# A change to a kernel

A Trainium2 kernel in raw Bass. Each change is traced through the code before it is run; then its result is given, and at the end why.

## The inputs

From the reference program:

~~~python
kernel_name = 'mk_flamingo_gated_d1_seqx_r4_7771a1'
~~~

The reference program's inputs, by name, type and shape:

~~~text
x: float32 [4, 1024, 256]
ctx_1024: float32 [4, 154, 256]
g_xattn: float32 [1]
g_ffn: float32 [1]
L0_xattn_Wq: float32 [256, 256]
L0_xattn_bq: float32 [256]
L0_xattn_Wk: float32 [256, 256]
L0_xattn_bk: float32 [256]
L0_xattn_Wv: float32 [256, 256]
L0_xattn_bv: float32 [256]
L0_xattn_Wo: float32 [256, 256]
L0_xattn_bo: float32 [256]
L0_ffn_w_fc: float32 [1024, 256]
L0_ffn_b_fc: float32 [1024]
L0_ffn_w_proj: float32 [256, 1024]
L0_ffn_b_proj: float32 [256]
~~~

## The kernel

This version passes the check below. Parts that the changes do not touch are left out, as marked.

~~~python
from contextlib import ExitStack
import concourse.bass as bass
from concourse import mybir
ALU = mybir.AluOpType
ACT = mybir.ActivationFunctionType
AX = mybir.AxisListType
F32 = mybir.dt.float32
BF16 = mybir.dt.bfloat16
I32 = mybir.dt.int32
P = 128
EXPONENT = 0x7F800000
TINY = 2.0 ** -126
ROUND_F32 = 1.5 * 2.0 ** 20
MASKED = -1.0e11
EPS = 1e-5
def build(nc, x, ctx_in, g_xattn, g_ffn, Wq, bq, Wk, bk, Wv, bv, Wo, bo, w_fc, b_fc, w_proj, b_proj, out):
    B, S, D = x.shape
    CTX = ctx_in.shape[1]
    HID = w_fc.shape[0]
    BLK = 32
    HEADS, DH = 16, 16
    KC = D // P
    XB, HB = D // BLK, HID // BLK
    HC = HID // P
    T = S // P
    GT = 4
    NG = T // GT
# ... lines 28 to 36 left out
    UNITS = [(rb, list(range(HG))) for rb in range(RB - 1)] + [(RB - 1, [0, 1]), (RB - 1, [2, 3])]
    NU = len(UNITS)
    KEYS = [min(32 * (rb + 1), CTX) for rb, _ in UNITS]
    SCORES = [(rb, par) for rb in range(RB) for par in range(2)]
    NS = len(SCORES)
# ... lines 42 to 44 left out
    with ExitStack() as stack:
        def sb(name, shape, dt=F32):
            return stack.enter_context(nc.sbuf_tensor(name, shape, dt))
        def ps(name, shape, dt=F32):
            return stack.enter_context(nc.psum_tensor(name, shape, dt))
        def sem(name):
            return stack.enter_context(nc.semaphore(name))
        ident_b = sb("ident_b", [P, P], BF16)
        ident_f = sb("ident_f", [P, P])
        fold = sb("fold", [P, 32])
# ... lines 55 to 67 left out
        tanh_g = sb("tanh_g", [P, 2])
# ... lines 69 to 78 left out
        wfcT = sb("wfcT", [P, KC, HID], BF16)
        wprojT = sb("wprojT", [P, HC, D], BF16)
# ... lines 81 to 99 left out
        mask_rden = sb("mask_rden", [P, 4, 4])
        outs = sb("outs", [P, 4, 4, DH])
# ... lines 102 to 108 stand in the diff
        rstd = sb("rstd", [P, GT])
        mr = sb("mr", [P, GT])
        shift = sb("shift", [P, GT])
        xn = sb("xn", [P, GT, D])
        x_amax = sb("x_amax", [P, GT, XB])
        x_exp = sb("x_exp", [P, GT, XB])
        x_magic = sb("x_magic", [P, GT, XB])
        xq = sb("xq", [P, GT, D], BF16)
        xqT = sb("xqT", [P, GT, KC, P], BF16)
        h = sb("h", [P, 4, HID])
        h_amax = sb("h_amax", [P, 2, HB])
        h_exp = sb("h_exp", [P, 2, HB])
        h_magic = sb("h_magic", [P, 2, HB])
# ... lines 122 to 133 stand in the diff
        x_in = [sem(f"x_in{g}") for g in range(NG)]
        stored = [sem(f"stored{g}") for g in range(NG)]
# ... lines 136 to 139 left out
        w_amax_done, w_exp_done, w_magic_done, w_added, wq_done, wT_tr, wT_sb = (
            sem(n) for n in ("w_amax_done", "w_exp_done", "w_magic_done", "w_added", "wq_done", "wT_tr", "wT_sb"))
# ... lines 142 to 146 left out
        score_mm, max_done, probs_done, pT_tr, pT_sb, pv_mm, rden_done, mrden_done, outs_done, oT_mm, oT_sb = (
# ... lines 148 to 150 left out
        x1_done, bn_done, mv_done, rstd_step, rstd_done, xn_done = (
            sem(n) for n in ("x1_done", "bn_done", "mv_done", "rstd_step", "rstd_done", "xn_done"))
        x_amax_done, x_exp_done, x_magic_done, x_added, xq_done, xT_tr, xT_sb = (
            sem(n) for n in ("x_amax_done", "x_exp_done", "x_magic_done", "x_added", "xq_done", "xT_tr", "xT_sb"))
        fc_mm, gelu_done, h_amax_done, h_exp_done, h_magic_done, h_added, hq_done, hT_tr, hT_sb, y_mm = (
            sem(n) for n in ("fc_mm", "gelu_done", "h_amax_done", "h_exp_done", "h_magic_done", "h_added",
                             "hq_done", "hT_tr", "hT_sb", "y_mm"))
        y_free = sem("y_free")
        x_groups = x.rearrange("b (g n p) d -> (b g) p n d", p=P, g=NG)
        out_groups = out.rearrange("b (g n p) d -> (b g) p n d", p=P, g=NG)
        def group_of(view, b, g):
            return view[bass.ds(NG * b + g, 1), :, :, :].rearrange("o p n d -> (o p) n d")
# ... lines 163 to 166 left out
        def _(sp):
            def load_attention(b, later):
                if later:
                    sp.wait_ge(rowsn_done, b)
                    sp.wait_ge(ctxT_tr, b)
                sp.dma_start(ctx0[:, :], batch_rows(ctx_in, b, 0, P)).then_inc(ctx_rows_in, 16)
                sp.dma_start(ctx1[:, :], batch_rows(ctx_in, b, P, R1)).then_inc(ctx_rows_in, 16)
                sp.dma_start(rows0[:, :], batch_rows(x, b, FIRST, P)).then_inc(rows_in, 16)
# ... lines 175 to 185 stand in the diff
            sp.dma_start(wv_sb[:, :, :], Wv.rearrange("(c p) n -> p c n", p=P)).then_inc(weights_in, 16)
            sp.dma_start(wo_sb[:, :, :], Wo.rearrange("(c p) n -> p c n", p=P)).then_inc(weights_in, 16)
            load_x(0, 0, False)
            sp.dma_start(wproj_raw[:, :, :], w_proj.rearrange("(c p) k -> p c k", p=P)).then_inc(wproj_in, 16)
            load_x(0, 1, False)
# ... lines 191 to 202 stand in the diff
                nc.gpsimd.memset(a[:, :], 0.0).then_inc(zeroed, 1)
            nc.gpsimd.memset(rowsT[:, :, :], 0.0).then_inc(zeroed, 1)
# ... lines 205 to 221 left out
            def att_rstd(b):
                pool.wait_ge(a_mv_done, 2 * b + 2)
                nc.gpsimd.tensor_tensor(a_ve[:, :], a_mv[:, :, 1], eps[:, 0:2], ALU.add).then_inc(a_rstd_step, 1)
# ... lines 225 to 227 left out
                nc.gpsimd.tensor_tensor(a_mr[:, :], a_mv[:, :, 0], a_rstd[:, :], ALU.mult).then_inc(a_rstd_step, 1)
                pool.wait_ge(a_rstd_step, 3 * b + 3)
# ... lines 230 to 245 stand in the diff
                pool.wait_ge(mv_done, n + 1)
                nc.gpsimd.tensor_tensor(ve[:, :], mv[:, :, 1], eps[:, :], ALU.add).then_inc(rstd_step, 1)
# ... lines 248 to 250 left out
                nc.gpsimd.tensor_tensor(mr[:, :], mv[:, :, 0], rstd[:, :], ALU.mult).then_inc(rstd_step, 1)
# ... lines 252 to 261 left out
            pool.wait_ge(bias_split, 3)
            nc.gpsimd.tensor_tensor(bias_rest[:, 1, :], bias_rest[:, 0, :], bias_hi[:, 1, :], ALU.subtract)\
# ... lines 264 to 281 stand in the diff
                else:
                    pe.wait_ge(resa_done, b)
                for c in range(KC):
# ... lines 285 to 295 stand in the diff
                for c in range(KC):
                    for k in range(KC):
# ... lines 298 to 309 stand in the diff
                for k in range(KC):
# ... lines 311 to 316 stand in the diff
                    mean = att_b[64 * (hg % 2):64 * (hg % 2) + 64, hg // 2:hg // 2 + 1]
# ... lines 318 to 323 stand in the diff
                i.then_inc(resm_mm, 1)
            def scores(b, s):
                rb, par = SCORES[s]
                n, keys, bank = NS * b + s, BKEYS[rb], score_ps[par]
# ... lines 328 to 334 left out
                part = slice(64 * par, 64 * par + 64)
# ... lines 336 to 342 left out
            def turn_probs(b, u):
                rb, gs = UNITS[u]
# ... lines 345 to 349 left out
                for i, hg in enumerate(gs):
                    at = prob_at(rb, hg)
# ... lines 352 to 354 left out
                    if keys > P:
                        last = tr(att_a[0:keys - P, (2 + i) * P:(3 + i) * P], probs[:, at + P:at + keys],
                                  ident_f[:, :])
                last.then_inc(pT_tr, 1)
            def weigh_values(b, u):
# ... lines 360 to 367 stand in the diff
                              start=True, stop=(keys <= P))
                    if keys > P:
                        last = mm(att_b[:, i * (VG + 1):(i + 1) * (VG + 1)], probsT[0:keys - P, 2 + i, :],
                                  v1[:, hg, :], start=False, stop=True)
                last.then_inc(pv_mm, 1)
# ... lines 373 to 381 stand in the diff
                pe.wait_ge(oT_sb, NU * b + NU)
                for t in range(2):
                    first = R1 + P * t
                    for c in range(KC):
                        last = mm(att_a[:, t * D:(t + 1) * D], attT[:, c, first:first + P], wo_sb[:, c, :],
                                  start=(c == 0), stop=(c == KC - 1))
                last.then_inc(resa_mm, 1)
            def turn_x(b, g):
# ... lines 390 to 396 stand in the diff
                if t % GT == 0:
                    pe.wait_ge(xT_sb, NG * b + t // GT + 1)
                for s in range(2):
                    if not (first and t == 0):
                        pe.wait_ge(gelu_done, 2 * n - 1 + s)
                    cols = slice(s * HALF, (s + 1) * HALF)
                    mm(fc_ps[s][:, :], ones_b[:, :], bias3[:, cols], start=True, stop=False)
                    for c in range(KC):
                        last = mm(fc_ps[s][:, :], xqT[:, t % GT, c, :], wfcT[:, c, cols], start=False,
                                  stop=(c == KC - 1))
                    last.then_inc(fc_mm, 1)
# ... lines 408 to 414 stand in the diff
                pe.wait_ge(y_free, n + 1)
                mm(y_ps[:, 0:D], ones_b[:, :], bias3[:, HID:HID + D], start=True, stop=False)
                pe.wait_ge(hT_sb, n + 1)
                for c in range(HC):
# ... lines 419 to 468 stand in the diff
            body(B - 1, False)
        @block.scalar
        def _(act):
            run = nc.scalar.activation
            def norm_rows(b):
                act.wait_ge(rows_in, 32 * b + 32)
                act.wait_ge(a_rstd_done, b + 1)
                run(rowsn0[:, :], rows0[:, :], ACT.Identity, bias=a_shift[:, 0:1], scale=a_rstd[:, 0:1])
                run(rowsn1[:, :], rows1[:, :], ACT.Identity, bias=a_shift[0:R1, 1:2], scale=a_rstd[0:R1, 1:2])\
                    .then_inc(rowsn_done, 1)
            def copy_ctxT(b):
                act.wait_ge(ctxT_tr, b + 1)
                run(ctxT[:, :, :], att_a[:, 0:KC * CTX], ACT.Copy).then_inc(ctxT_sb, 1)
            def copy_kT(b):
                act.wait_ge(k_mm, b + 1)
                for c in range(KC):
                    last = run(kT[:, c, :], att_a[:, c * CTX:(c + 1) * CTX], ACT.Identity, bias=bk_sb[:, c:c + 1])
                last.then_inc(kT_sb, 1)
            def copy_qT(b):
                act.wait_ge(q_mm, b + 1)
                for c in range(KC):
                    last = run(qT[:, c, :], att_b[:, c * ROWS:(c + 1) * ROWS], ACT.Identity, bias=bq_sb[:, c:c + 1])
                last.then_inc(qT_sb, 1)
# ... lines 492 to 500 left out
            def copy_probsT(b, u):
# ... lines 502 to 508 left out
            def norm_x(b, g):
                act.wait_ge(rstd_done, NG * b + g + 1)
                for t in range(GT):
                    last = run(xn[:, t, :], xt[:, g, t, :], ACT.Identity, bias=shift[:, t:t + 1],
                               scale=rstd[:, t:t + 1])
# ... lines 514 to 520 stand in the diff
                    act.wait_ge(fc_mm, 2 * n + s + 1)
# ... lines 522 to 552 stand in the diff
            act.dma_start(bv_rows[:, :], bv[None, :].broadcast_to([P, D])).then_inc(small_in, 16)
            act.dma_start(bo_rows[:, :], bo[None, :].broadcast_to([P, D])).then_inc(small_in, 16)
            act.dma_start(gates[:, 0:1], g_xattn[None, :].broadcast_to([P, 1])).then_inc(small_in, 16)
            act.dma_start(gates[:, 1:2], g_ffn[None, :].broadcast_to([P, 1])).then_inc(small_in, 16)
# ... lines 557 to 570 left out
            for r, (need, part) in enumerate(((1, bias_hi[:, 0, :]), (3, bias_hi[:, 1, :]), (4, bias_rest[:, 1, :]))):
                act.wait_ge(bias_split, need)
                run(bias3[32 * r:32 * r + 1, 0:HID].rearrange("a (w k) -> a w k", k=HB),
                    part[:, 0:HID].rearrange("a (k w) -> a w k", w=BLK), ACT.Copy)
# ... lines 575 to 584 stand in the diff
            for u in range(NU):
                copy_probsT(0, u)
            with act.Fori(0, B - 1) as b:
# ... lines 588 to 590 left out
        def _(dve):
            tt, ts, red = nc.vector.tensor_tensor, nc.vector.tensor_scalar, nc.vector.tensor_reduce
            def att_stats(b):
                dve.wait_ge(rows_in, 32 * b + 32)
                nc.vector.bn_stats(a_bn[:, 0, :], rows0[:, :]).then_inc(a_bn_done, 1)
                nc.vector.bn_stats(a_bn[0:R1, 1, :], rows1[:, :]).then_inc(a_bn_done, 1)
                dve.drain()
                nc.vector.bn_aggr(a_mv[:, 0, :], a_bn[:, 0, :]).then_inc(a_mv_done, 1)
                nc.vector.bn_aggr(a_mv[0:R1, 1, :], a_bn[0:R1, 1, :]).then_inc(a_mv_done, 1)
            def copy_rowsT(b):
                dve.wait_ge(rowsT_tr, b + 1)
                nc.vector.tensor_copy(rowsT[:, :, 0:CTX],
                                      att_b[:, 0:KC * ROWS].rearrange("p (c r) -> p c r", c=KC)[:, :, 0:CTX])\
                    .then_inc(rowsT_sb, 1)
            def spread_q(b):
                dve.wait_ge(qT_sb, b + 1)
                for c in range(KC):
                    q = qT[:, c, :].rearrange("p (o n r) -> p o n r", o=1, r=32)
                    last = tt(qdiag[:, c, :, :, :].rearrange("p n j r -> p j n r"), q.broadcast_to([P, 4, RB, 32]),
                              query_mask[:, :, None, None].broadcast_to([P, 4, RB, 32]), ALU.mult)
                last.then_inc(q_sb, 1)
            def copy_v(b):
                dve.wait_ge(v_mm, b + 1)
                tt(v0[:, :, 0:VG], att_a[:, 0:D].rearrange("p (g n) -> p g n", g=HG),
                   bv_rows[:, :].rearrange("p (g n) -> p g n", g=HG), ALU.add)
                tt(v1[:, :, 0:VG], att_a[0:R1, D:2 * D].rearrange("p (g n) -> p g n", g=HG),
                   bv_rows[0:R1, :].rearrange("p (g n) -> p g n", g=HG), ALU.add).then_inc(v_sb, 1)
            def spread_mean(b):
                dve.wait_ge(mean_mm, b + 1)
                nc.vector.tensor_copy(attT[:, :, 0:P], att_b[:, 0:KC, None].broadcast_to([P, KC, P]))\
                    .then_inc(mean_sb, 1)
            def mean_residual(b, later):
                dve.wait_ge(resm_mm, b + 1)
                if later:
                    dve.wait_ge(x1_done, NG * b)
                nc.vector.scalar_tensor_tensor(out=res_mean[:, :], in0=att_a[:, 0:D], scalar=tanh_g[:, 0:1],
                                               in1=gated_bo[:, :], op0=ALU.mult, op1=ALU.add).then_inc(resm_done, 1)
            def max_scores(b, s):
                rb, par = SCORES[s]
                keys = BKEYS[rb]
                dve.wait_ge(score_mm, NS * b + s + 1)
                red(neg_max[:, rb, par, :], score_ps[par][:, 0:2 * keys].rearrange("p (g k) -> p g k", k=keys),
                    AX.X, ALU.max, negate=True).then_inc(max_done, 1)
            def weigh_outs(b, u):
# ... lines 635 to 640 left out
                tt(mask_rden[:, 0:gs, :], head_mask[:, None, :].broadcast_to([P, gs, 4]),
                   rden[:, 0:gs, None].broadcast_to([P, gs, 4]), ALU.mult).then_inc(mrden_done, 1)
                dve.wait_ge(mrden_done, n + 1)
                tt(outs[:, 0:gs, :, :], pv[:, :, 0:VG].rearrange("p g (j d) -> p g j d", j=4),
                   mask_rden[:, 0:gs, :, None].broadcast_to([P, gs, 4, DH]), ALU.mult).then_inc(outs_done, 1)
            def copy_oT(b, u):
                rb, gs = UNITS[u]
# ... lines 648 to 655 stand in the diff
                nc.vector.scalar_tensor_tensor(out=res_att[:, :, :], in0=att_a[:, :].rearrange("p (t d) -> p t d", t=2),
                                               scalar=tanh_g[:, 0:1],
                                               in1=gated_bo[:, None, :].broadcast_to([P, 2, D]),
                                               op0=ALU.mult, op1=ALU.add).then_inc(resa_done, 1)
            def stats_x(b, g):
                n = NG * b + g
                dve.wait_ge(x1_done, n + 1)
                for t in range(GT):
                    nc.vector.bn_stats(bn[:, t, :], xt[:, g, t, :]).then_inc(bn_done, 1)
                dve.drain()
# ... lines 666 to 672 stand in the diff
                    apply_absolute_value=True).then_inc(x_amax_done, 1)
                dve.wait_ge(x_amax_done, n + 1)
                ts(x_exp[:, :, :].bitcast(I32), x_amax[:, :, :].bitcast(I32), EXPONENT, None, ALU.bitwise_and)\
# ... lines 676 to 743 stand in the diff
            dve.wait_ge(mask_step, 1)
            dve.wait_ge(const_done, 5)
            for q in range(4):
                part = slice(32 * q, 32 * q + 32)
# ... lines 748 to 764 left out
            for i, loaded in enumerate(((wfc_in, 64), (wproj_in, 16))):
                dve.wait_ge(*loaded)
                n, k = (HC, XB) if i == 0 else (KC, HB)
                red(w_amax[:, i, :].rearrange("p (c k) -> p c k", k=k), raw[i], AX.X, ALU.max,
                    apply_absolute_value=True).then_inc(w_amax_done, 1)
# ... lines 770 to 773 left out
                ts(w_magic[:, i, :], w_exp[:, i, :], TINY, ROUND_F32, ALU.max, ALU.mult).then_inc(w_magic_done, 1)
                dve.wait_ge(w_magic_done, i + 1)
                magic = w_magic[:, i, :].rearrange("p (c o k) -> p c o k", c=n, o=1).broadcast_to([P, n, BLK, k])
                summed = h[:, 2 * i:2 * i + 2, :].rearrange("p a f -> p (a f)").rearrange("p (c w k) -> p c w k", c=n, k=k)
                quant = hq[:, 2 * i:2 * i + 2, :].rearrange("p a f -> p (a f)").rearrange("p (c w k) -> p c w k", c=n, k=k)
                tt(summed, raw[i].rearrange("p c k w -> p c w k"), magic, ALU.add).then_inc(w_added, 1)
# ... lines 780 to 788 stand in the diff
            body(B - 1, False)
# ... lines 790 to 792 left out
def kernel(**inputs):
# ... lines 794 to 798 left out
    for name in _INS:
        a = np.ascontiguousarray(inputs[name])
        arrays[f"in_{name}"] = a
        args.append(nc.dram_tensor(f"in_{name}", a.shape, mybir.dt.from_np(a.dtype), kind="ExternalInput").ap())
    x = inputs["x"]
    args.append(nc.dram_tensor("out_0", x.shape, mybir.dt.from_np(x.dtype), kind="ExternalOutput").ap())
    build(nc, *args)
    return run_bass_kernel_spmd(nc, [arrays], core_ids=[0]).results[0]["out_0"]
~~~

## The check

Each version is built for the chip and then run in the instruction-level simulator with its race detector on. The run must end, and the outputs must be finite and agree with the reference within bounds. A version can fail by a data race, a semaphore race, a deadlock, NaN or inf, wrong values, a read of memory that it has not written, or a refusal by the build. The simulator fills memory that was never written with NaN and refuses most reads of bytes that still belong to an earlier tile.

## Change 1, to the kernel above

~~~diff
--- before.py
+++ after.py
@@ -102,7 +102,9 @@
         attT = sb("attT", [P, KC, P + ROWS])
         res_mean = sb("res_mean", [P, D])
         res_att = sb("res_att", [P, 2, D])
+        xin = sb("xin", [P, NG, GT, D])
         xt = sb("xt", [P, NG, GT, D])
+        result = sb("result", [P, NG, GT, D])
         bn = sb("bn", [P, GT, 6])
         mv = sb("mv", [P, GT, 2])
         ve = sb("ve", [P, GT])
@@ -122,12 +124,14 @@
         hq = sb("hq", [P, 4, HID], BF16)
         hqT = sb("hqT", [P, 2, HC, P], BF16)
         fc_ps = [ps(f"fc_ps{i}", [P, HALF]) for i in range(2)]
-        hT_ps = [ps(f"hT_ps{i}", [P, HC, P], BF16) for i in range(2)]
+        hT_ps = ps("hT_ps", [P, HC, P], BF16)
         y_ps = ps("y_ps", [P, 512])
-        xT_ps = ps("xT_ps", [P, GT, KC, P], BF16)
+        xT_ps = ps("xT_ps", [P, HC, P], BF16)
         att_a = ps("att_a", [P, 512])
         att_b = ps("att_b", [P, 512])
+        oT_ps = ps("oT_ps", [P, KC, 32])
         score_ps = [att_a, att_b]
+        w_ps = [hT_ps, xT_ps]
         rows_in, ctx_rows_in = sem("rows_in"), sem("ctx_rows_in")
         weights_in, wfc_in, wproj_in, small_in, bias_in = (
             sem(n) for n in ("weights_in", "wfc_in", "wproj_in", "small_in", "bias_in"))
@@ -175,11 +179,11 @@
                 sp.dma_start(rows1[:, :], batch_rows(x, b, FIRST + P, R1)).then_inc(rows_in, 16)
             def load_x(b, g, later):
                 if later:
-                    sp.wait_ge(stored[g], 16 * b)
-                sp.dma_start(xt[:, g, :, :], group_of(x_groups, b, g)).then_inc(x_in[g], 16)
+                    sp.wait_ge(x1_done, NG * (b - 1) + g + 1)
+                sp.dma_start(xin[:, g, :, :], group_of(x_groups, b, g)).then_inc(x_in[g], 16)
             def store(b, g):
                 sp.wait_ge(y_free, 1 + T * b + GT * (g + 1))
-                sp.dma_start(group_of(out_groups, b, g), xt[:, g, :, :]).then_inc(stored[g], 16)
+                sp.dma_start(group_of(out_groups, b, g), result[:, g, :, :]).then_inc(stored[g], 16)
             load_attention(0, False)
             sp.dma_start(wk_sb[:, :, :], Wk.rearrange("(c p) n -> p c n", p=P)).then_inc(weights_in, 16)
             sp.dma_start(wq_sb[:, :, :], Wq.rearrange("(c p) n -> p c n", p=P)).then_inc(weights_in, 16)
@@ -191,12 +195,13 @@
             with sp.Fori(0, B - 1) as b:
                 load_attention(b + 1, True)
                 for g in range(NG):
+                    load_x(b + 1, g, True)
+                for g in range(NG):
                     store(b, g)
-                    load_x(b + 1, g, True)
             for g in range(NG):
                 store(B - 1, g)
             for g in range(NG):
-                sp.wait_ge(stored[g], 16 * B)
+                sp.wait_ge(stored[g], 16 * B + 16)
         @block.gpsimd
         def _(pool):
             for a in (ident_b, ident_f, first_causal, bias3):
@@ -230,16 +235,18 @@
                 nc.gpsimd.tensor_tensor(a_shift[:, :], a_mr[:, :], minus_one[:, 0:2], ALU.mult).then_inc(a_rstd_done, 1)
             def add_residual(b, g):
                 pool.wait_ge(x_in[g], 16 * b + 16)
+                if not (isinstance(b, int) and b == 0):
+                    pool.wait_ge(y_free, T * (b - 1) + GT * (g + 1) + 1)
                 if g == 0:
                     pool.wait_ge(resm_done, b + 1)
-                    nc.gpsimd.tensor_tensor(xt[:, g, :, :], xt[:, g, :, :],
+                    nc.gpsimd.tensor_tensor(xt[:, g, :, :], xin[:, g, :, :],
                                             res_mean[:, None, :].broadcast_to([P, GT, D]), ALU.add)\
                         .then_inc(x1_done, 1)
                 else:
-                    nc.gpsimd.tensor_tensor(xt[:, g, 0:2, :], xt[:, g, 0:2, :],
+                    nc.gpsimd.tensor_tensor(xt[:, g, 0:2, :], xin[:, g, 0:2, :],
                                             res_mean[:, None, :].broadcast_to([P, 2, D]), ALU.add)
                     pool.wait_ge(resa_done, b + 1)
-                    nc.gpsimd.tensor_tensor(xt[:, g, 2:4, :], xt[:, g, 2:4, :], res_att[:, :, :], ALU.add)\
+                    nc.gpsimd.tensor_tensor(xt[:, g, 2:4, :], xin[:, g, 2:4, :], res_att[:, :, :], ALU.add)\
                         .then_inc(x1_done, 1)
             def ffn_rstd(b, g):
                 n = NG * b + g
@@ -264,18 +271,18 @@
                 .then_inc(bias_split, 1)
             add_residual(0, 0)
             ffn_rstd(0, 0)
+            add_residual(0, 1)
             with pool.Fori(0, B - 1) as b:
-                add_residual(b, 1)
+                att_rstd(b + 1)
                 ffn_rstd(b, 1)
-                att_rstd(b + 1)
                 add_residual(b + 1, 0)
                 ffn_rstd(b + 1, 0)
-            add_residual(B - 1, 1)
+                add_residual(b + 1, 1)
             ffn_rstd(B - 1, 1)
         @block.tensor
         def _(pe):
             mm, tr = nc.tensor.matmul, nc.tensor.transpose
-            def att_project(b):
+            def turn_ctx(b):
                 pe.wait_ge(ctx_rows_in, 32 * b + 32)
                 if isinstance(b, int) and b == 0:
                     pe.wait_ge(const_done, 2)
@@ -285,11 +292,13 @@
                     tr(att_a[:, c * CTX:c * CTX + P], ctx0[:, c * P:(c + 1) * P], ident_f[:, :])
                     i = tr(att_a[:, c * CTX + P:(c + 1) * CTX], ctx1[:, c * P:(c + 1) * P], ident_f[0:R1, 0:R1])
                 i.then_inc(ctxT_tr, 1)
+            def turn_rows(b):
                 pe.wait_ge(rowsn_done, b + 1)
                 for c in range(KC):
                     tr(att_b[:, c * ROWS:c * ROWS + P], rowsn0[:, c * P:(c + 1) * P], ident_f[:, :])
                     i = tr(att_b[:, c * ROWS + P:c * ROWS + CTX], rowsn1[:, c * P:(c + 1) * P], ident_f[0:R1, 0:R1])
                 i.then_inc(rowsT_tr, 1)
+            def project_k(b):
                 pe.wait_ge(ctxT_sb, b + 1)
                 if isinstance(b, int) and b == 0:
                     pe.wait_ge(weights_in, 64)
@@ -298,12 +307,14 @@
                         i = mm(att_a[:, c * CTX:(c + 1) * CTX], wk_sb[:, k, c * P:(c + 1) * P], ctxT[:, k, :],
                                start=(k == 0), stop=(k == KC - 1))
                 i.then_inc(k_mm, 1)
+            def project_q(b):
                 pe.wait_ge(rowsT_sb, b + 1)
                 for c in range(KC):
                     for k in range(KC):
                         i = mm(att_b[:, c * ROWS:(c + 1) * ROWS], wq_sb[:, k, c * P:(c + 1) * P], rowsT[:, k, :],
                                start=(k == 0), stop=(k == KC - 1))
                 i.then_inc(q_mm, 1)
+            def project_v(b):
                 pe.wait_ge(kT_sb, b + 1)
                 for k in range(KC):
                     mm(att_a[:, 0:D], ctxT[:, k, 0:P], wv_sb[:, k, :], start=(k == 0), stop=(k == KC - 1))
@@ -311,6 +322,7 @@
                     i = mm(att_a[0:R1, D:2 * D], ctxT[:, k, P:CTX], wv_sb[:, k, :], start=(k == 0),
                            stop=(k == KC - 1))
                 i.then_inc(v_mm, 1)
+            def mean_values(b):
                 pe.wait_ge(qT_sb, b + 1)
                 pe.wait_ge(v_sb, b + 1)
                 for hg in range(HG):
@@ -318,6 +330,7 @@
                     mm(mean, v0[:, hg, 0:VG], inv_ctx[:, :], start=True, stop=False)
                     i = mm(mean, v1[:, hg, 0:VG], inv_ctx[0:R1, :], start=False, stop=True)
                 i.then_inc(mean_mm, 1)
+            def project_mean(b):
                 pe.wait_ge(mean_sb, b + 1)
                 for c in range(KC):
                     i = mm(att_a[:, 0:D], attT[:, c, 0:P], wo_sb[:, c, :], start=(c == 0), stop=(c == KC - 1))
@@ -360,8 +373,6 @@
                 rb, gs = UNITS[u]
                 n, keys = NU * b + u, KEYS[u]
                 pe.wait_ge(pT_sb, n + 1)
-                if u >= 1:
-                    pe.wait_ge(oT_sb, n)
                 for i, hg in enumerate(gs):
                     k = min(keys, P)
                     last = mm(att_b[:, i * (VG + 1):(i + 1) * (VG + 1)], probsT[0:k, i, :], v0[0:k, hg, :],
@@ -373,9 +384,11 @@
             def turn_outs(b, u):
                 rb, gs = UNITS[u]
                 pe.wait_ge(outs_done, NU * b + u + 1)
+                if u >= 1:
+                    pe.wait_ge(oT_sb, NU * b + u)
                 for i, hg in enumerate(gs):
                     part = slice(64 * (hg % 2), 64 * (hg % 2) + 64)
-                    last = mm(att_b[part, 384 + 32 * (hg // 2):416 + 32 * (hg // 2)], outs[:, i, :, :], fold[:, :],
+                    last = mm(oT_ps[part, hg // 2, :], outs[:, i, :, :], fold[:, :],
                               start=True, stop=True)
                 last.then_inc(oT_mm, 1)
             def project_attention(b):
@@ -390,7 +403,7 @@
                 pe.wait_ge(xq_done, NG * b + g + 1)
                 for t in range(GT):
                     for c in range(KC):
-                        last = tr(xT_ps[:, t, c, :], xq[:, t, c * P:(c + 1) * P], ident_b[:, :])
+                        last = tr(xT_ps[:, KC * t + c, :], xq[:, t, c * P:(c + 1) * P], ident_b[:, :])
                 last.then_inc(xT_tr, 1)
             def fc(b, t, first):
                 n = T * b + t
@@ -408,7 +421,7 @@
             def turn_h(b, t):
                 pe.wait_ge(hq_done, T * b + t + 1)
                 for c in range(HC):
-                    last = tr(hT_ps[t % 2][:, c, :], hq[:, t % 4, c * P:(c + 1) * P], ident_b[:, :])
+                    last = tr(hT_ps[:, c, :], hq[:, t % 4, c * P:(c + 1) * P], ident_b[:, :])
                 last.then_inc(hT_tr, 1)
             def proj(b, t):
                 n = T * b + t
@@ -419,50 +432,87 @@
                     last = mm(y_ps[:, 0:D], hqT[:, t % 2, c, :], wprojT[:, c, :], start=False, stop=(c == HC - 1))
                 last.then_inc(y_mm, 1)
             def body(b, more):
-                fc(b, 2, False); fc(b, 3, False)
-                turn_h(b, 0); turn_h(b, 1); proj(b, 0); proj(b, 1)
-                turn_x(b, 1)
-                if more:
-                    att_project(b + 1)
-                fc(b, 4, False); fc(b, 5, False)
-                if more:
-                    for s in range(NS):
-                        scores(b + 1, s)
-                turn_h(b, 2); turn_h(b, 3); proj(b, 2); proj(b, 3)
-                fc(b, 6, False); fc(b, 7, False)
-                if more:
-                    for u in range(3):
-                        turn_probs(b + 1, u); weigh_values(b + 1, u); turn_outs(b + 1, u)
-                turn_h(b, 4); turn_h(b, 5); proj(b, 4); proj(b, 5)
-                if more:
-                    turn_x(b + 1, 0)
-                    fc(b + 1, 0, False); fc(b + 1, 1, False)
-                    for u in range(3, NU):
-                        turn_probs(b + 1, u); weigh_values(b + 1, u); turn_outs(b + 1, u)
-                    project_attention(b + 1)
-                turn_h(b, 6); turn_h(b, 7); proj(b, 6); proj(b, 7)
-            att_project(0)
+                for k in range(T):
+                    turn_h(b, k)
+                    if k == 0 and more:
+                        turn_ctx(b + 1)
+                    if k == 1 and more:
+                        project_q(b + 1)
+                    if k == 3 and more:
+                        scores(b + 1, 0); scores(b + 1, 1)
+                    if k == 4 and more:
+                        scores(b + 1, 4); scores(b + 1, 5)
+                    if k == 5 and more:
+                        turn_probs(b + 1, 0)
+                    if k == 6 and more:
+                        weigh_values(b + 1, 1); turn_probs(b + 1, 2)
+                    if k == 7 and more:
+                        turn_outs(b + 1, 3); weigh_values(b + 1, 4); turn_probs(b + 1, 5)
+                    if k + 2 < T:
+                        fc(b, k + 2, False)
+                    elif more:
+                        fc(b + 1, k + 2 - T, False)
+                    if k == 0 and more:
+                        project_k(b + 1)
+                    if k == 1 and more:
+                        project_v(b + 1)
+                    if k == 2 and more:
+                        mean_values(b + 1)
+                    if k == 3 and more:
+                        scores(b + 1, 2)
+                    if k == 4 and more:
+                        scores(b + 1, 6); scores(b + 1, 7)
+                    if k == 5 and more:
+                        weigh_values(b + 1, 0); turn_probs(b + 1, 1)
+                    if k == 6 and more:
+                        turn_outs(b + 1, 1); weigh_values(b + 1, 2); turn_probs(b + 1, 3)
+                    if k == 7 and more:
+                        turn_outs(b + 1, 4); weigh_values(b + 1, 5)
+                    proj(b, k)
+                    if k == 0 and more:
+                        turn_rows(b + 1)
+                    if k == 1:
+                        turn_x(b, 1)
+                    if k == 2 and more:
+                        project_mean(b + 1)
+                    if k == 3 and more:
+                        scores(b + 1, 3)
+                    if k == 4 and more:
+                        scores(b + 1, 8); scores(b + 1, 9)
+                    if k == 5 and more:
+                        turn_x(b + 1, 0)
+                        turn_outs(b + 1, 0)
+                    if k == 6 and more:
+                        turn_outs(b + 1, 2); weigh_values(b + 1, 3); turn_probs(b + 1, 4)
+                    if k == 7 and more:
+                        turn_outs(b + 1, 5)
+                        project_attention(b + 1)
+            turn_ctx(0); turn_rows(0); project_k(0); project_q(0); project_v(0); mean_values(0); project_mean(0)
             pe.wait_ge(masks_done, 1)
             for s in range(NS):
                 scores(0, s)
             for k in range(2):
                 pe.wait_ge(wq_done, 1)
                 for c in range(HC):
-                    last = tr(hT_ps[k][:, c, :], hq[:, c // 4, (c % 4) * D + k * P:(c % 4) * D + (k + 1) * P],
+                    last = tr(w_ps[k][:, c, :], hq[:, c // 4, (c % 4) * D + k * P:(c % 4) * D + (k + 1) * P],
                               ident_b[:, :])
                 last.then_inc(wT_tr, 1)
             for k in range(2):
                 pe.wait_ge(wq_done, 2)
                 pe.wait_ge(wT_sb, k + 1)
                 for c in range(HC):
-                    last = tr(hT_ps[k][:, c, :], hq[:, 2 + k, c * P:(c + 1) * P], ident_b[:, :])
+                    last = tr(w_ps[k][:, c, :], hq[:, 2 + k, c * P:(c + 1) * P], ident_b[:, :])
                 last.then_inc(wT_tr, 1)
+            pe.wait_ge(wT_sb, 4)
             turn_x(0, 0)
             pe.wait_ge(bias3_done, 3)
-            pe.wait_ge(wT_sb, 4)
             fc(0, 0, True); fc(0, 1, True)
+            turn_probs(0, 0)
             for u in range(NU):
-                turn_probs(0, u); weigh_values(0, u); turn_outs(0, u)
+                weigh_values(0, u)
+                if u + 1 < NU:
+                    turn_probs(0, u + 1)
+                turn_outs(0, u)
             project_attention(0)
             with pe.Fori(0, B - 1) as b:
                 body(b, True)
@@ -514,7 +564,7 @@
                 last.then_inc(xn_done, 1)
             def copy_xT(b, g):
                 act.wait_ge(xT_tr, NG * b + g + 1)
-                run(xqT[:, :, :, :], xT_ps[:, :, :, :], ACT.Copy).then_inc(xT_sb, 1)
+                run(xqT[:, :, :, :], xT_ps[:, :, :], ACT.Copy).then_inc(xT_sb, 1)
             def gelu(b, t):
                 n = T * b + t
                 for s in range(2):
@@ -522,31 +572,44 @@
                     run(h[:, t % 4, s * HALF:(s + 1) * HALF], fc_ps[s][:, :], ACT.Gelu).then_inc(gelu_done, 1)
             def copy_hT(b, t):
                 act.wait_ge(hT_tr, T * b + t + 1)
-                run(hqT[:, t % 2, :, :], hT_ps[t % 2][:, :, :], ACT.Copy).then_inc(hT_sb, 1)
+                run(hqT[:, t % 2, :, :], hT_ps[:, :, :], ACT.Copy).then_inc(hT_sb, 1)
             def body(b, more):
-                gelu(b, 2); gelu(b, 3)
-                copy_hT(b, 0); copy_hT(b, 1)
-                norm_x(b, 1)
-                copy_xT(b, 1)
-                if more:
-                    norm_rows(b + 1); copy_ctxT(b + 1); copy_kT(b + 1); copy_qT(b + 1)
-                gelu(b, 4); gelu(b, 5)
-                if more:
-                    for s in range(NS):
-                        exp_scores(b + 1, s)
-                copy_hT(b, 2); copy_hT(b, 3)
-                gelu(b, 6); gelu(b, 7)
-                if more:
-                    for u in range(3):
-                        copy_probsT(b + 1, u)
-                copy_hT(b, 4); copy_hT(b, 5)
-                if more:
-                    norm_x(b + 1, 0)
-                    copy_xT(b + 1, 0)
-                    gelu(b + 1, 0); gelu(b + 1, 1)
-                    for u in range(3, NU):
-                        copy_probsT(b + 1, u)
-                copy_hT(b, 6); copy_hT(b, 7)
+                for k in range(T):
+                    if k == 1:
+                        norm_x(b, 1)
+                    if k == 5 and more:
+                        norm_x(b + 1, 0)
+                    if k == 4 and more:
+                        exp_scores(b + 1, 4); exp_scores(b + 1, 5)
+                    copy_hT(b, k)
+                    if k == 0 and more:
+                        copy_ctxT(b + 1)
+                    if k == 1 and more:
+                        copy_qT(b + 1)
+                    if k == 4 and more:
+                        exp_scores(b + 1, 6); exp_scores(b + 1, 7); exp_scores(b + 1, 8); exp_scores(b + 1, 9)
+                    if k == 5 and more:
+                        copy_probsT(b + 1, 0)
+                    if k == 6 and more:
+                        copy_probsT(b + 1, 2)
+                    if k == 7 and more:
+                        copy_probsT(b + 1, 5)
+                    if k + 2 < T:
+                        gelu(b, k + 2)
+                    elif more:
+                        gelu(b + 1, k + 2 - T)
+                    if k == 0 and more:
+                        norm_rows(b + 1); copy_kT(b + 1)
+                    if k == 1:
+                        copy_xT(b, 1)
+                    if k == 3 and more:
+                        for s in range(4):
+                            exp_scores(b + 1, s)
+                    if k == 5 and more:
+                        copy_probsT(b + 1, 1)
+                        copy_xT(b + 1, 0)
+                    if k == 6 and more:
+                        copy_probsT(b + 1, 3); copy_probsT(b + 1, 4)
             as_cols = "(c p) -> p c"
             act.dma_start(bk_sb[:, :], bk.rearrange(as_cols, p=P), allow_slow_non_contiguous=True).then_inc(small_in, 16)
             act.dma_start(bq_sb[:, :], bq.rearrange(as_cols, p=P), allow_slow_non_contiguous=True).then_inc(small_in, 16)
@@ -575,10 +638,10 @@
                 run(bias3[32 * r:32 * r + 1, HID:HID + D], part[:, HID:HID + D], ACT.Copy).then_inc(bias3_done, 1)
             for k in range(2):
                 act.wait_ge(wT_tr, k + 1)
-                run(wfcT[:, k, :], hT_ps[k][:, :, :], ACT.Copy).then_inc(wT_sb, 1)
+                run(wfcT[:, k, :], w_ps[k][:, :, :], ACT.Copy).then_inc(wT_sb, 1)
             for k in range(2):
                 act.wait_ge(wT_tr, k + 3)
-                run(wprojT[:, :, k * P:(k + 1) * P], hT_ps[k][:, :, :], ACT.Copy).then_inc(wT_sb, 1)
+                run(wprojT[:, :, k * P:(k + 1) * P], w_ps[k][:, :, :], ACT.Copy).then_inc(wT_sb, 1)
             norm_x(0, 0)
             copy_xT(0, 0)
             gelu(0, 0); gelu(0, 1)
@@ -648,8 +711,7 @@
                 w = KEYS[u] - 32 * rb
                 dve.wait_ge(oT_mm, NU * b + u + 1)
                 c0, c1 = gs[0] // 2, gs[-1] // 2 + 1
-                src = att_b[:, 384:448].rearrange("p (c r) -> p c r", c=KC)
-                nc.vector.tensor_copy(attT[:, c0:c1, P + 32 * rb:P + 32 * rb + w], src[:, c0:c1, 0:w])\
+                nc.vector.tensor_copy(attT[:, c0:c1, P + 32 * rb:P + 32 * rb + w], oT_ps[:, c0:c1, 0:w])\
                     .then_inc(oT_sb, 1)
             def att_residual(b):
                 dve.wait_ge(resa_mm, b + 1)
@@ -666,7 +728,7 @@
                 for t in range(GT):
                     last = nc.vector.bn_aggr(mv[:, t, :], bn[:, t, :])
                 last.then_inc(mv_done, 1)
-            def quant_x(b, g):
+            def quant_x_scale(b, g):
                 n = NG * b + g
                 dve.wait_ge(xn_done, n + 1)
                 red(x_amax[:, :, :], xn[:, :, :].rearrange("p t (k w) -> p t k w", w=BLK), AX.X, ALU.max,
@@ -676,68 +738,124 @@
                     .then_inc(x_exp_done, 1)
                 dve.wait_ge(x_exp_done, n + 1)
                 ts(x_magic[:, :, :], x_exp[:, :, :], TINY, ROUND_F32, ALU.max, ALU.mult).then_inc(x_magic_done, 1)
+            def quant_x_add(b, g):
+                n = NG * b + g
                 dve.wait_ge(x_magic_done, n + 1)
                 magic = x_magic[:, :, None, :].broadcast_to([P, GT, BLK, XB])
-                xqv = xq[:, :, :].rearrange("p t (w k) -> p t w k", k=XB)
                 xnv = xn[:, :, :].rearrange("p t (k w) -> p t w k", w=BLK)
                 tt(xnv, xnv, magic, ALU.add).then_inc(x_added, 1)
+            def quant_x_subtract(b, g):
+                n = NG * b + g
                 dve.wait_ge(x_added, n + 1)
-                tt(xqv, xnv, magic, ALU.subtract).then_inc(xq_done, 1)
-            def quant_h(b, j):
-                for t in (2 * j, 2 * j + 1):
-                    dve.wait_ge(gelu_done, 2 * (T * b + t) + 2)
-                    red(h_amax[:, t % 2, :], h[:, t % 4, :].rearrange("p (w k) -> p k w", k=HB), AX.X, ALU.max,
-                        apply_absolute_value=True).then_inc(h_amax_done, 1)
-                n = T // 2 * b + j
-                dve.wait_ge(h_amax_done, 2 * n + 2)
-                ts(h_exp[:, :, :].bitcast(I32), h_amax[:, :, :].bitcast(I32), EXPONENT, None, ALU.bitwise_and)\
+                magic = x_magic[:, :, None, :].broadcast_to([P, GT, BLK, XB])
+                tt(xq[:, :, :].rearrange("p t (w k) -> p t w k", k=XB),
+                   xn[:, :, :].rearrange("p t (k w) -> p t w k", w=BLK), magic, ALU.subtract).then_inc(xq_done, 1)
+            def quant_h_max(b, t):
+                n = T * b + t
+                dve.wait_ge(gelu_done, 2 * n + 2)
+                red(h_amax[:, t % 2, :], h[:, t % 4, :].rearrange("p (w k) -> p k w", k=HB), AX.X, ALU.max,
+                    apply_absolute_value=True).then_inc(h_amax_done, 1)
+            def quant_h_scale(b, t):
+                n = T * b + t
+                dve.wait_ge(h_amax_done, n + 1)
+                ts(h_exp[:, t % 2, :].bitcast(I32), h_amax[:, t % 2, :].bitcast(I32), EXPONENT, None, ALU.bitwise_and)\
                     .then_inc(h_exp_done, 1)
                 dve.wait_ge(h_exp_done, n + 1)
-                ts(h_magic[:, :, :], h_exp[:, :, :], TINY, ROUND_F32, ALU.max, ALU.mult).then_inc(h_magic_done, 1)
+                ts(h_magic[:, t % 2, :], h_exp[:, t % 2, :], TINY, ROUND_F32, ALU.max, ALU.mult)\
+                    .then_inc(h_magic_done, 1)
+            def quant_h_add(b, t):
+                n = T * b + t
                 dve.wait_ge(h_magic_done, n + 1)
-                views = []
-                for t in (2 * j, 2 * j + 1):
-                    hv = h[:, t % 4, :].rearrange("p (w k) -> p w k", k=HB)
-                    qv = hq[:, t % 4, :].rearrange("p (w k) -> p w k", k=HB)
-                    magic = h_magic[:, t % 2, None, :].broadcast_to([P, BLK, HB])
-                    views.append((qv, hv, magic))
-                    tt(hv, hv, magic, ALU.add).then_inc(h_added, 1)
-                for i, (qv, hv, magic) in enumerate(views):
-                    dve.wait_ge(h_added, 2 * n + i + 1)
-                    tt(qv, hv, magic, ALU.subtract).then_inc(hq_done, 1)
+                hv = h[:, t % 4, :].rearrange("p (w k) -> p w k", k=HB)
+                tt(hv, hv, h_magic[:, t % 2, None, :].broadcast_to([P, BLK, HB]), ALU.add).then_inc(h_added, 1)
+            def quant_h_subtract(b, t):
+                n = T * b + t
+                dve.wait_ge(h_added, n + 1)
+                tt(hq[:, t % 4, :].rearrange("p (w k) -> p w k", k=HB),
+                   h[:, t % 4, :].rearrange("p (w k) -> p w k", k=HB),
+                   h_magic[:, t % 2, None, :].broadcast_to([P, BLK, HB]), ALU.subtract).then_inc(hq_done, 1)
             def add_y(b, t):
+                g = t // GT
+                if t % GT == 0:
+                    dve.wait_ge(stored[g], 16 * b + 16)
                 dve.wait_ge(y_mm, T * b + t + 1)
-                nc.vector.scalar_tensor_tensor(out=xt[:, t // GT, t % GT, :], in0=y_ps[:, 0:D], scalar=tanh_g[:, 1:2],
-                                               in1=xt[:, t // GT, t % GT, :], op0=ALU.mult, op1=ALU.add)\
+                nc.vector.scalar_tensor_tensor(out=result[:, g, t % GT, :], in0=y_ps[:, 0:D], scalar=tanh_g[:, 1:2],
+                                               in1=xt[:, g, t % GT, :], op0=ALU.mult, op1=ALU.add)\
                     .then_inc(y_free, 1)
             def body(b, more):
-                quant_h(b, 0)
-                stats_x(b, 1)
-                add_y(b, 0); add_y(b, 1)
-                quant_x(b, 1)
-                if more:
-                    att_stats(b + 1); copy_rowsT(b + 1); spread_q(b + 1); copy_v(b + 1)
-                    spread_mean(b + 1); mean_residual(b + 1, True)
-                quant_h(b, 1)
-                if more:
-                    for s in range(NS):
-                        max_scores(b + 1, s)
-                add_y(b, 2); add_y(b, 3)
-                quant_h(b, 2)
-                if more:
-                    stats_x(b + 1, 0)
-                    for u in range(3):
-                        weigh_outs(b + 1, u); copy_oT(b + 1, u)
-                add_y(b, 4); add_y(b, 5)
-                if more:
-                    quant_x(b + 1, 0)
-                quant_h(b, 3)
-                if more:
-                    for u in range(3, NU):
-                        weigh_outs(b + 1, u); copy_oT(b + 1, u)
-                    att_residual(b + 1)
-                add_y(b, 6); add_y(b, 7)
+                for k in range(T):
+                    at, t = (b, k + 1) if k + 1 < T else (b + 1, 0)
+                    quant = k + 1 < T or more
+                    if quant:
+                        quant_h_max(at, t)
+                    if k == 0 and more:
+                        att_stats(b + 1)
+                    if k == 1 and more:
+                        copy_rowsT(b + 1)
+                    if k == 3 and more:
+                        mean_residual(b + 1, True)
+                        max_scores(b + 1, 0)
+                    if k == 4 and more:
+                        max_scores(b + 1, 4)
+                    if k == 5 and more:
+                        quant_x_scale(b + 1, 0)
+                    if k == 6 and more:
+                        weigh_outs(b + 1, 1)
+                    if k == 7 and more:
+                        weigh_outs(b + 1, 4); copy_oT(b + 1, 3)
+                    if quant:
+                        quant_h_scale(at, t)
+                    if k == 0:
+                        stats_x(b, 1)
+                    if k == 1:
+                        quant_x_scale(b, 1)
+                    if k == 2 and more:
+                        spread_q(b + 1)
+                    if k == 3 and more:
+                        max_scores(b + 1, 1)
+                    if k == 4 and more:
+                        max_scores(b + 1, 5)
+                    if k == 5 and more:
+                        quant_x_add(b + 1, 0)
+                    if quant:
+                        quant_h_add(at, t)
+                    if k == 1:
+                        quant_x_add(b, 1)
+                    if k == 2 and more:
+                        copy_v(b + 1)
+                    if k == 3 and more:
+                        max_scores(b + 1, 2)
+                    if k == 4 and more:
+                        stats_x(b + 1, 0)
+                        max_scores(b + 1, 6); max_scores(b + 1, 7)
+                    if k == 5 and more:
+                        quant_x_subtract(b + 1, 0)
+                        weigh_outs(b + 1, 0)
+                    if k == 6 and more:
+                        weigh_outs(b + 1, 2); copy_oT(b + 1, 1)
+                    if k == 7 and more:
+                        weigh_outs(b + 1, 5); copy_oT(b + 1, 4)
+                    if quant:
+                        quant_h_subtract(at, t)
+                    if k == 1:
+                        quant_x_subtract(b, 1)
+                    if k == 2 and more:
+                        spread_mean(b + 1)
+                    if k == 3 and more:
+                        max_scores(b + 1, 3)
+                    if k == 4 and more:
+                        max_scores(b + 1, 8); max_scores(b + 1, 9)
+                    add_y(b, k)
+                    if k == 5 and more:
+                        copy_oT(b + 1, 0)
+                    if k == 6 and more:
+                        weigh_outs(b + 1, 3); copy_oT(b + 1, 2)
+                    if k == 7 and more:
+                        copy_oT(b + 1, 5)
+                        att_residual(b + 1)
             dve.sem_inc(y_free, 1)
+            for g in range(NG):
+                dve.sem_inc(stored[g], 16)
             dve.wait_ge(zeroed, 14)
             att_stats(0)
             nc.vector.memset(head_mask[:, :], 0.0).then_inc(mask_step, 1)
@@ -780,9 +898,15 @@
                 dve.wait_ge(w_added, i + 1)
                 tt(quant, summed, magic, ALU.subtract).then_inc(wq_done, 1)
             stats_x(0, 0)
-            quant_x(0, 0)
+            quant_x_scale(0, 0); quant_x_add(0, 0); quant_x_subtract(0, 0)
             for u in range(NU):
                 weigh_outs(0, u); copy_oT(0, u)
+                if u == 2:
+                    quant_h_max(0, 0); quant_h_scale(0, 0)
+                if u == 3:
+                    quant_h_add(0, 0)
+                if u == 4:
+                    quant_h_subtract(0, 0)
             att_residual(0)
             with dve.Fori(0, B - 1) as b:
                 body(b, True)
~~~

### Trace

1. Hunks in order.
- New SBUF `xin`, `result`. PSUM: one `hT_ps`, `xT_ps` 3-D, new `oT_ps`, `w_ps`.
- SP: `load_x` fills `xin` and waits `x1_done`; `store` reads `result`; loads precede stores; final wait `16*B+16`.
- Pool: `add_residual` does `xin`→`xt` with a `y_free` wait; loop reordered.
- PE: `att_project` split in seven; the `oT_sb` wait moves from `weigh_values` to `turn_outs`; new body and prologue.
- ACT: new operands and body.
- DVE: quantisers split, the hidden one per tile; `add_y` writes `result` and waits `stored[g]`; `sem_inc(stored[g], 16)`; new body.

2. Sizes. The bodies give T=8, NG=2, NU=6, NS=10; 16 heads of 16 give D=256, KC=2. `xT_ps[:, KC*t+c, :]` reaches index 7, so HC=8 is needed; `c // 4` indexing into `hq` with 4·D columns agrees with HID=1024. Banks: two `fc_ps`, `hT_ps` (2 KiB), `y_ps`, `xT_ps`, `att_a`, `att_b` make 7; `oT_ps` (256 bytes) takes the eighth. SBUF grows 16 KiB; the total cannot be formed. Pool touches only SBUF; `copy_oT` has one PSUM input. `copy_xT` moves 1024 elements on both sides in the order t, c.

3. `xin`. Can a load overwrite unread rows? `load_x(1,0)` waits `x1_done` ≥ 1 and `load_x(1,1)` ≥ 2, the increments of `add_residual(0,0)` and `(0,1)`. Pool has then passed its `x_in[g]` wait of 16, so the next 16 cannot meet it. For g=1 the increment sits on the second add; the Trainium skill, GPSIMD Engine Reference, states that each core keeps its own 16 partitions and starts the next instruction as soon as it finishes its share of the one before, which covers the first add.

4. `xt`. `add_residual(1,0)` waits `y_free` ≥ 5: the preset 1 plus `add_y(0,0..3)`. `(1,1)` waits 9, `add_y(0,7)`. The readers `stats_x` and `norm_x` feed the chain that ends in those `add_y`. All four tiles of each group are written before `x1_done` rises.

5. `result` and `stored`. `add_y(0,0)` waits 16, met by the preset only, since `store(0,0)` waits `y_free` ≥ 5, which follows it. `add_y(1,0)` waits 32, which is `store(0,0)` landed; `store(1,0)` waits `y_free` ≥ 13, so one DMA is in flight per semaphore. The end value 16+16B equals the final wait. The Trainium skill, DMA: Bandwidth & Descriptors, asks for a dedicated DMA semaphore that is 0 at first use; here it holds 16 from DVE. The counts stay unambiguous multiples of 16, and the printed lines show no check that enforces the rule. This stays open as a risk.

6. Single `hT_ps`. `turn_h(b,k)` follows `proj(b,k-1)`, which holds `pe.wait_ge(hT_sb, n + 1)`, so the previous copy has finished. For the first, `pe.wait_ge(wT_sb, 4)` covers both `w_ps` banks before `turn_x(0,0)` and `turn_h(0,0)`. `hqT[t%2]` is rewritten after `hT_tr` of tile t, a PE instruction later than `proj(t-2)`; the Trainium skill, TensorE: Matmul & The Clock Gate, states that matmuls end in program order.

7. Hidden quantiser. Counts are now one per tile: tile (0,0) in the prologue, tile k+1 in DVE step k, (b+1,0) at k=7. `turn_h(0,3)` waits `hq_done` ≥ 4, tiles 0..3. Slot reuse: `fc(t)` follows `turn_h(t-2)`, which waited `hq_done`; `gelu(t)` waits `fc_mm`; `quant_h_max(t)` waits `gelu_done`. That chain frees `h[t%4]`, `hq[t%4]` and `h_magic[t%2]`. `h_amax` and `h_exp` are freed by the `h_exp_done` and `h_magic_done` waits.

8. x path. `turn_x(b,1)` at k=1 follows `fc(b,3)`, and `turn_x(b+1,0)` at k=5 follows `fc(b,7)`, so `copy_xT` overwrites `xqT` after its readers. `fc` at t%4==0 waits `xT_sb`, freeing `xT_ps`. Each `norm_x` follows, on ACT, the previous `copy_xT`, whose `xT_tr` wait implies `xq_done`: `xn` and `xq` are free. `stats_x` follows the previous `quant_x_scale`, whose `xn_done` wait frees `mv`, `rstd`, `shift`.

9. Removed `oT_sb` wait. Can `weigh_values(u)` overwrite `att_b` under `weigh_outs(u-1)`? PE order is values0, probs1, outs0 | values1, probs2, outs1, values2, probs3, outs2, values3, probs4 | outs3, values4, probs5, outs4, values5, outs5. Every `weigh_values(u)` follows `turn_outs(u-1)` with `pe.wait_ge(outs_done, ...)`; the prologue loop has the same order. `turn_probs(u+1)` follows `weigh_values(u)`, whose `pT_sb` wait frees `att_a`, and `probsT` is rewritten after that `pT_tr`. `outs` is rewritten after `pv_mm(u+1)`, later than `turn_outs(u)`. `oT_ps` is guarded by `oT_sb` ≥ 6b+u, and for u=0 by the wait in `project_attention`. Unit 4 writes and reads chunk 0, unit 5 chunk 1.

10. Split projections. `att_a`: `turn_ctx` (`resa_done`), `project_k` (`ctxT_sb`), `project_v` (`kT_sb`), `project_mean` (after `v_sb`). `att_b`: `turn_rows` after `outs_done` of unit 5, `project_q` (`rowsT_sb`), `mean_values` (`qT_sb`). Moving `project_k` before `turn_rows` separates nothing that shares a bank. The waits in `scores`, `exp_scores` and `turn_probs` are left out.

11. Cycles, step by step.
- k=0: `turn_rows` needs `norm_rows`, after `gelu(2)`, fed by `att_stats` and `att_rstd`, first in Pool's loop. `stats_x(b,1)` needs `add_residual(b,1)`, issued before the loop or at the previous trip's end.
- k=1: `copy_rowsT` follows `quant_h_max(2)`, whose gelu ran at k=0; `norm_x(b,1)` leads ACT's step; `turn_x` gets `xq_done` before `add_y(1)`.
- k=2: `copy_v`, `spread_mean` precede `add_y(2)`; `proj(2)` needs only `add_y(1)`.
- k=3: `mean_residual` waits `x1_done` ≥ 2(b+1), already met. Exps 0..3 follow `gelu(5)`, and `fc(5)` precedes `scores(2)`, so even a wait for bank reuse resolves.
- k=4: exps 4, 5, then `copy_hT(4)`, so `proj(4)` and scores 8, 9 run. `stats_x(b+1,0)` needs `add_y(3)` and `resm_done`, both from k=3. `gelu(6)` comes before `fc(7)` needs it.
- k=5: `copy_probsT(0)` precedes `gelu(7)`; `turn_x` needs the subtract that precedes `weigh_outs(0)`; `copy_xT` closes ACT's step.
- k=6, 7: each `turn_outs(u)` needs `weigh_outs(u)` and `copy_oT(u-1)`, which DVE issues in that order; `copy_probsT` 2..5 each follow their transposes.
- SP: `load_attention(b+2)` follows `store(b,1)`, which needs `add_y(b,7)`; nothing in body b needs it.
- Prologue: `quant_h_max(0,0)` needs `gelu(0,0)`, issued before the copies. With `more` false only feed-forward work remains. No cycle appears.

12. Weighing. No unordered access, count mismatch or cycle follows from the printed lines. The open risks are the preset on `stored[g]`, then the unseen waits in `scores` and `turn_probs`. The riskiest new access is `weigh_values` writing `att_b` without the old wait, closed by `pe.wait_ge(outs_done, NU * b + u + 1)` in the preceding `turn_outs`. The version is expected to pass.

Verdict before the run: it passes the check (chance of passing: 66 in 100).

### Result

The version passed the check.

## Why change 1 passed

A near version failed with a data race:

~~~text
PsumBankConflict: PSUM bank conflict (core 0): PE WRITE(att_b) and the earlier DVE READ(att_b) both use PSUM bank 7, partitions 0-31, and nothing orders them: the earlier instruction is DVE instruction #64 and engine PE is only synchronized with DVE instructions through #63.
Prior Instruction I-1824 : DVE TensorCopy wait:S[oT_mm]>=1 out=[dt.float32@attT_set+128:[[576, 128], [288, 2], [1, 32]]] in=[dt.float32@att_b_set+384:[[512, 128], [1, 64]]]  update:S[oT_sb]++1
[cut]
~~~

From that version to this one (the hunks that bear on the fault; 7 others are left out):

~~~diff
--- before.py
+++ after.py
@@ -125,10 +125,12 @@
         hqT = sb("hqT", [P, 2, HC, P], BF16)
         fc_ps = [ps(f"fc_ps{i}", [P, HALF]) for i in range(2)]
-        hT_ps = [ps(f"hT_ps{i}", [P, HC, P], BF16) for i in range(2)]
+        hT_ps = ps("hT_ps", [P, HC, P], BF16)
         y_ps = ps("y_ps", [P, 512])
-        xT_ps = ps("xT_ps", [P, GT, KC, P], BF16)
+        xT_ps = ps("xT_ps", [P, HC, P], BF16)
         att_a = ps("att_a", [P, 512])
         att_b = ps("att_b", [P, 512])
+        oT_ps = ps("oT_ps", [P, KC, 32])
         score_ps = [att_a, att_b]
+        w_ps = [hT_ps, xT_ps]
         rows_in, ctx_rows_in = sem("rows_in"), sem("ctx_rows_in")
         weights_in, wfc_in, wproj_in, small_in, bias_in = (
@@ -387,5 +389,5 @@
                 for i, hg in enumerate(gs):
                     part = slice(64 * (hg % 2), 64 * (hg % 2) + 64)
-                    last = mm(att_b[part, 384 + 32 * (hg // 2):416 + 32 * (hg // 2)], outs[:, i, :, :], fold[:, :],
+                    last = mm(oT_ps[part, hg // 2, :], outs[:, i, :, :], fold[:, :],
                               start=True, stop=True)
                 last.then_inc(oT_mm, 1)
@@ -710,6 +712,5 @@
                 dve.wait_ge(oT_mm, NU * b + u + 1)
                 c0, c1 = gs[0] // 2, gs[-1] // 2 + 1
-                src = att_b[:, 384:448].rearrange("p (c r) -> p c r", c=KC)
-                nc.vector.tensor_copy(attT[:, c0:c1, P + 32 * rb:P + 32 * rb + w], src[:, c0:c1, 0:w])\
+                nc.vector.tensor_copy(attT[:, c0:c1, P + 32 * rb:P + 32 * rb + w], oT_ps[:, c0:c1, 0:w])\
                     .then_inc(oT_sb, 1)
             def att_residual(b):
~~~

The easiest place to break was the removal of `pe.wait_ge(oT_sb, n)` from `weigh_values`. In the earlier kernel that wait kept `weigh_values(u)`, which writes `att_b`, behind `copy_oT(u-1)`, which read `att_b[:, 384:448]`.

The message enforces the bank rule: two engines on one bank × quadrant must be ordered, even at disjoint columns.

The near version kept the folded outputs in `att_b` with the wait already moved into `turn_outs`. I-1824 waits `oT_mm>=1` and increments `oT_sb`, so it is `copy_oT(0, 0)`. The message as cut does not name the PE write. It is likely `weigh_values(0, 1)`, which follows `turn_outs(0, 0)` and waits only on `pT_sb`. PE was then synchronized through DVE #63, likely the `outs_done` increment, and the copy is #64.

This version holds through `oT_ps = ps("oT_ps", [P, KC, 32])`. `turn_outs` writes it and `copy_oT` reads `oT_ps[:, c0:c1, 0:w]`, in the bank that the single `hT_ps` frees. `pe.wait_ge(oT_sb, NU * b + u)` orders its reuse for u ≥ 1; for u = 0 the `oT_sb` wait in the previous batch's `project_attention` does. The unit-phase DVE reader left on `att_b` is `weigh_outs`, covered by the `outs_done` wait in the preceding `turn_outs`. A chip run: not run.

The trace in hindsight. The cause was reached in part. Step 9 decided it, but tested `weigh_values` only against `weigh_outs`. Step 12 names the `outs_done` wait as the closing line; the near version had that wait and failed. The move of `copy_oT` to `oT_ps`, counted in step 2, closes the removed wait.

Step 11 is false at "`proj(2)` needs only `add_y(1)`": it also holds `pe.wait_ge(hT_sb, n + 1)`, value 3 at b=0. It is also false at "which DVE issues in that order" for u=1: `copy_oT(0)` is issued at k=5, before `weigh_outs(1)` at k=6. No cycle follows from that order.

Step 2 inferred its sizes; steps 10 and 11 rested on left-out waits in `scores`, `exp_scores` and `turn_probs`. The pass settles those and the preset on `stored[g]` for the check. The DMA page's rule of a semaphore at 0 stays open for the chip.

To carry over. When a wait before a matmul into a PSUM tensor is removed or moved, list every other engine's read or write of that bank, at disjoint columns too. Find for each the wait, or the move to another bank or quadrant, that now keeps it apart.
